# A change to a kernel

A Trainium2 kernel in raw Bass. Each change is traced through the code before it is run; then its result is given, and at the end why.

## The inputs

The reference program's inputs, by name, type and shape:

~~~text
x: float32 [32, 128, 128]
ctx_1024: float32 [32, 77, 128]
mask_Bx1xSxS2_ff1: float32 [32, 1, 128, 77]
L0_attn_Wq: float32 [128, 128]
L0_attn_Wk: float32 [128, 128]
L0_attn_Wv: float32 [128, 128]
L0_attn_Wo: float32 [128, 128]
L0_attn_gn_weight: float32 [128]
L0_attn_gn_bias: float32 [128]
L0_xattn_wq_w: float32 [128, 128]
L0_xattn_wq_b: float32 [128]
L0_xattn_wk_w: float32 [128, 128]
L0_xattn_wk_b: float32 [128]
L0_xattn_wv_w: float32 [128, 128]
L0_xattn_wv_b: float32 [128]
L0_xattn_wo_w: float32 [128, 128]
L0_xattn_wo_b: float32 [128]
L0_ffn_ln1_g: float32 [128]
L0_ffn_ln1_b: float32 [128]
L0_ffn_attn_w: float32 [128, 128]
L0_ffn_ln2_g: float32 [128]
L0_ffn_ln2_b: float32 [128]
L0_ffn_gate_w: float32 [8, 128]
L0_ffn_gate_proj: float32 [8, 512, 128]
L0_ffn_up_proj: float32 [8, 512, 128]
L0_ffn_down_proj: float32 [8, 128, 512]
L1_attn_W_write: float32 [128, 128]
L1_attn_W_read: float32 [128, 128]
L1_attn_decay: float32 []
L1_attn_log_alpha: float32 []
L1_xattn_Wq: float32 [128, 128]
L1_xattn_Wk: float32 [128, 128]
L1_xattn_Wv: float32 [128, 128]
L1_xattn_Wp: float32 [128, 128]
L1_xattn_bp: float32 [128]
L1_xattn_lq1: float32 [4]
L1_xattn_lk1: float32 [4]
L1_xattn_lq2: float32 [4]
L1_xattn_lk2: float32 [4]
L1_xattn_subln_w: float32 [8]
L1_ffn_Wg: float32 [8, 128]
L1_ffn_W1: float32 [8, 256, 128]
L1_ffn_W2: float32 [8, 128, 256]
L1_ffn_W3: float32 [8, 256, 128]
~~~

## The kernel

This version passes the check below. Parts that the changes do not touch are left out, as marked.

~~~python
import math
from contextlib import ExitStack
import concourse.bass as bass
import numpy as np
from concourse import mybir
F32 = mybir.dt.float32
ALU = mybir.AluOpType
ACT = mybir.ActivationFunctionType
AX = mybir.AxisListType
RMAX = bass.bass_isa.ReduceOp.max
P = 128
STOP = 6
class Engines:
# ... lines 14 to 16 left out
        self.queue = {e: [] for e in self.ORDER}
        self.progress, self.count, self.last = {}, {}, {}
    def sem(self, name):
        return self.ctx.enter_context(self.nc.semaphore(name))
    def stage(self, name):
        for e in self.ORDER[1:]:
            self.progress[e] = self.sem(f"{name}_{e}_done")
            self.count[e] = 0
    def do(self, engine, what, *waits, tell=True):
        step = [[w for w in waits if w is not None], what, None, 1]
        self.queue[engine].append(step)
        if not tell:
            return None
        self.count[engine] += 1
        step[2] = self.progress[engine]
        token = (self.progress[engine], self.count[engine])
        self.last[engine] = token
        return token
    def dma(self, engine, name, out, in_, *waits, **how):
        s = self.sem(f"{name}_landed")
        self.queue[engine].append([[w for w in waits if w is not None],
                                   lambda e: e.dma_start(out, in_, **how), s, 16])
        return (s, 16)
    def wait(self, engine, *waits):
        self.queue[engine].append([[w for w in waits if w is not None], None, None, 0])
    def join(self):
        ends = dict(self.last)
        for e in self.ORDER:
            self.wait(e, *[t for f, t in ends.items() if f != e])
    def emit(self, block):
        def body(name):
            def run(eng):
                seen = {}
                for waits, what, s, by in self.queue[name]:
# ... lines 51 to 63 left out
def build(nc, D, out):
    NB, S, C = D["x_tok"].shape[1], D["x_T"].shape[2], D["x_T"].shape[0]
    SK = D["ctx_T"].shape[2]
    GB = 4
    NG = NB // GB
    GN = GB * S
    EPS = 1e-5
    NE0, I0 = D["gate_T"].shape[1], D["gate_T"].shape[2]
    NE1, I1 = D["w1_T"].shape[1], D["w1_T"].shape[2]
    CAP = NB * S // NE1
    NEG = 1e9
    with ExitStack() as ctx:
        def sb(name, shape, dt=F32, scope=ctx):
            return scope.enter_context(nc.sbuf_tensor(name, shape, dt))
        E = Engines(nc, ctx)
        do = E.do
        ps = ctx.enter_context(nc.psum_tensor("ps", [P, 8, 512], F32))
        x_tok = sb("x_tok_sb", [P, NB, C])
        x_Tp = sb("x_T_sb", [P, NB * S + 8])
        x_T = x_Tp[:, 8:].rearrange("p (b t) -> p b t", b=NB)
# ... lines 84 to 88 left out
        rows = sb("rows_sb", [P, 3, P])
        gates = sb("gates_sb", [P, 2, 8])
        lams = sb("lams_sb", [P, 4, D["lams"].shape[2]])
        n_mats = D["mats"].shape[1]
        mats = sb("mats_sb", [P, n_mats, P])
        picks = sb("picks_sb", [P, D["picks"].shape[1]])
# ... lines 95 to 97 left out
        rstd = sb("rstd", [P, NB])
        minus_half = sb("minus_half", [P, P])
        EW = max(2 * NE0 * I0 + NE0 * I0, 2 * NE1 * I1 + NE1 * I1)
        expert_w = sb("expert_w", [P, EW])
        PJ = {n: i for i, n in enumerate(PROJ)}
# ... lines 103 to 109 stand in the diff
                for h in range(2)]
# ... lines 111 to 116 stand in the diff
        l_decay = E.dma("sync", "decay", decay_T[:, :, :], D["decay"])
# ... lines 118 to 123 stand in the diff
        gate_T = expert_w[:, 0:n0].rearrange("p (e i) -> p e i", e=NE0)
        up_T = expert_w[:, n0:2 * n0].rearrange("p (e i) -> p e i", e=NE0)
        down_T = expert_w[:, 2 * n0:3 * n0].rearrange("p (e k c) -> p e k c", e=NE0, c=C)
        l_moe0 = [E.dma("sync", "gate_T", gate_T, D["gate_T"]), E.dma("sync", "up_T", up_T, D["up_T"]),
# ... lines 128 to 133 stand in the diff
        def group(G):
            return slice(G * GB, (G + 1) * GB)
        def layer_stats(G, ready):
            t = ready
            for b in range(G * GB, (G + 1) * GB):
                t = do("vector", lambda e, b=b: e.bn_stats(stats[:, b, :], x_tok[:, b, :]), ready)
            for b in range(G * GB, (G + 1) * GB):
                t2 = do("vector", lambda e, b=b: e.bn_aggr(mv[:, b, :], stats[:, b, :]), t)
            g = group(G)
            t3 = do("gpsimd", lambda e: e.tensor_scalar(veps[:, g], mv[:, g, 1], EPS, None, ALU.add), t2)
            return do("gpsimd", lambda e: e.tensor_tensor(rstd[:, g], veps[:, g], minus_half[:, 0:GB], ALU.pow),
                      t3, t_half)
        def residual(G, summand, ready, times=1.0):
# ... lines 147 to 150 left out
        def normalize(G, ready, dst=None, *waits):
            dst = x_tok if dst is None else dst
            for i, b in enumerate(range(G * GB, (G + 1) * GB)):
                o = dst[:, b, :] if dst is x_tok else dst[:, i, :]
                t = do("vector", lambda e, b=b, o=o: e.tensor_scalar(
                    o, x_tok[:, b, :], mv[:, b, 0:1], rstd[:, b:b + 1], ALU.subtract, ALU.mult), ready, *waits)
            return t
        def turn(src, bank, *waits):
            for i in range(GB):
                t = do("tensor", lambda e, i=i, tile=src(i): e.transpose(ps[:, bank, i * S:(i + 1) * S], tile, ident),
                       *waits, l_mats, tell=i == GB - 1)
            return t
        def bank4(bank):
            return ps[:, bank, :].rearrange("p (b c) -> p b c", b=GB)
        def renew_xT(G, ready, bank, bank_free):
            t = turn(lambda i: x_tok[:, G * GB + i, :], bank, ready, bank_free)
            return do("scalar", lambda e: e.copy(x_T[:, group(G), :], bank4(bank)), t)
        def output():
# ... lines 169 to 174 stand in the diff
        NH, HD = 8, C // 8
        kT = sb("ret_kT", [P, 2, GN], scope=a_scope)
        qB = sb("ret_qB", [P, 2, 2, GN], scope=a_scope)
        vB = sb("ret_v", [P, 2, GB, 4, 2, 32], scope=a_scope)
        t_zero = do("gpsimd", lambda e: e.memset(vB[:, :, :, :, :, :], 0.0))
        aT = sb("ret_aT", [P, 3, 2, 2, S], scope=a_scope)
        yT = sb("ret_yT", [P, NB, S], scope=a_scope)
# ... lines 182 to 190 left out
        def ret_project(G, which):
# ... lines 192 to 204 left out
            else:
                for i in range(GB):
                    t = do("tensor", lambda e, i=i: e.matmul(ps[:, 7, i * S:(i + 1) * S], x_T[:, G * GB + i, :],
                                                             W("ret_v"), start=True, stop=True),
                           free7, tell=i == GB - 1)
                for i in range(GB):
                    flat = vB[:, s, i, :, :, :].rearrange("p g j c -> p g (j c)")
                    dst = bass.AP(tensor=flat.tensor, offset=flat.offset,
                                  ap=[list(flat.ap[0]), [64, 4], [48, 2], [1, HD]])
                    src = ps[:, 7, i * C:(i + 1) * C].rearrange("p (g j d) -> p g j d", g=4, d=HD)
# ... lines 215 to 231 left out
        def ret_values(u):
            b, h = divmod(u, 2)
            G, i = divmod(b, GB)
            bank = 4 + G % 2
# ... lines 236 to 247 left out
        def ret_turn(G):
            for b in range(G * GB, (G + 1) * GB):
                t3 = do("vector", lambda e, b=b: e.bn_stats(ystat[:, b, :], yT[:, b, :]), y_copied[G])
# ... lines 251 to 267 left out
        t3 = do("tensor", lambda e: e.matmul(ps[:, 6, 0:NB], headavg, ymv[:, :, 0], start=True, stop=True), t2)
# ... lines 269 to 280 left out
        for G in range(NG + 2):
# ... lines 282 to 298 left out
        def cross_attention(name, differential):
            scope = ExitStack()
            E.stage(name)
            NA = 2 if differential else 1
            NK = 4 * NA
            UH = 8
            VD = 8
            ND, NPB = 4, 6
# ... lines 307 to 339 left out
            def before(tokens, i):
                return tokens[i] if i >= 0 else None
            def project(G, which):
# ... lines 343 to 370 left out
                else:
# ... lines 372 to 376 left out
                    for i in range(GB):
# ... lines 378 to 383 left out
                        else:
                            bias = rows[0:SK, 0, :].rearrange("p (g j d) -> p g j d", g=4, d=VD)
                            free7 = do("vector", lambda e, dst=dst, src=src, bias=bias: e.tensor_tensor(
# ... lines 387 to 431 left out
            def normalizers(w):
# ... lines 433 to 435 left out
                for att in range(NA):
                    u = w * NA + att
                    l = sums[:, G % 2, att, i, 8 * half:8 * half + 8]
                    ts = do("vector", lambda e, u=u, l=l: e.tensor_reduce(l, pS[:, u % NPB, :, :], AX.X, ALU.add),
                            exp_done[u], before(c_done, G - 2))
                c0, c1 = coef[:, w % 2, :], coef[:, 2 + w % 2, :]
# ... lines 442 to 466 left out
            def values(w):
                nonlocal free6
                b, half = divmod(w, 2)
# ... lines 470 to 506 left out
            def context_out(G):
                nonlocal free7
                s = G % 2
                src = cN if differential else cT
                for i in range(GB):
                    t = do("tensor", lambda e, i=i: e.matmul(
                        ps[:, 7, i * C:(i + 1) * C], src[:, s, i * S:(i + 1) * S], W(name + "_o"),
                        start=True, stop=True), c_done[G], free7, tell=i == GB - 1)
                cT_used[s] = cN_used[s] = t
                b = rows[:, (2 if differential else 1):(3 if differential else 2), :].broadcast_to([P, GB, C])
                g = group(G)
                t2 = do("gpsimd", lambda e: e.tensor_tensor(x_tok[:, g, :], x_tok[:, g, :], b, ALU.add),
                        x_done[G], l_rows)
                E.wait("vector", t2)
                free7, pend[G] = residual(G, bank4(7), t)
            def finish(G):
# ... lines 523 to 528 stand in the diff
                neg_lam = sb(name + "_neg_lam", [P, 1], scope=scope)
                sub_w = sb(name + "_sub_w", [P, 1], scope=scope)
                for a in range(2):
                    ta = do("vector", lambda e, a=a: e.tensor_tensor(
                        lw[:, 4 * a:4 * a + 4], lams[:, 2 * a, :], lams[:, 2 * a + 1, :], ALU.mult), l_lams)
                for a in range(2):
                    tb = do("vector", lambda e, a=a: e.tensor_reduce(
                        lw[:, 8 + a:9 + a], lw[:, 4 * a:4 * a + 4], AX.X, ALU.add), ta)
                tc = do("scalar", lambda e: e.activation(lw[:, 10:12], lw[:, 8:10], ACT.Exp), tb)
# ... lines 538 to 550 left out
            for w in range(NW + per + LV):
# ... lines 552 to 564 left out
                if differential and G >= 1 and j == 4 and G - 1 < NG:
                    rms(G - 1)
                if G >= 1 and j == 6 and G - 1 < NG:
                    context_out(G - 1)
                if (G >= 1 and j == 7) and G - 1 < NG:
# ... lines 570 to 615 stand in the diff
            NT = 2 * NB + NE0
            NX = 4
            rows_d = nc.dram_tensor("moe_rows", (NB * S, C), F32, kind="Internal").ap()
            y_d = nc.dram_tensor("moe_y", (2 * NB * S, C), F32, kind="Internal").ap()
            hB = sb("moe_hB", [P, 3, GB, C], scope=scope)
            n1 = sb("moe_n", [P, 2, GB, C], scope=scope)
            n2 = sb("moe_n2", [P, 3, GB, C], scope=scope)
            nT = sb("moe_nT", [P, 2, GB, S], scope=scope)
            tT = sb("moe_tT", [P, 2, GN], scope=scope)
            lg = sb("moe_logits", [P, NB, NE0], scope=scope)
            free = [None] * 8
            xh_done, row_store = [None] * NG, [None] * NG
            l1_done, l2_done, n1_used, nT_used = [None] * NG, [None] * NG, [None] * 2, [None] * 2
            h_done, tT_used, n2_used = [None] * NG, [None] * 2, [None] * 3
            def stats_of(src, G, ready, *waits):
                for i in range(GB):
                    t = do("vector", lambda e, i=i, tile=src(i): e.bn_stats(stats[:, G * GB + i, :], tile), ready, *waits)
                for i in range(GB):
                    t2 = do("vector", lambda e, i=i: e.bn_aggr(mv[:, G * GB + i, :], stats[:, G * GB + i, :]), t)
                g = group(G)
                t3 = do("gpsimd", lambda e: e.tensor_scalar(veps[:, g], mv[:, g, 1], EPS, None, ALU.add), t2)
                return do("gpsimd", lambda e: e.tensor_tensor(rstd[:, g], veps[:, g], minus_half[:, 0:GB],
                                                              ALU.pow), t3, t_half)
            def normal(dst, src, G, ready, *waits):
                for i in range(GB):
                    b = G * GB + i
                    t = do("vector", lambda e, b=b, to=dst(i), tile=src(i): e.tensor_scalar(
                        to, tile, mv[:, b, 0:1], rstd[:, b:b + 1], ALU.subtract, ALU.mult), ready, *waits)
# ... lines 644 to 682 left out
            weight = sb("rt_weight", [P, 2, NB], scope=scope)
# ... lines 684 to 686 left out
            r_scope = ExitStack()
            wk = sb("rt_work", [P, 8, NB, NE0], scope=r_scope)
# ... lines 689 to 691 left out
            hi = sb("rt_hi", [P, 2, NB], scope=r_scope)
            lo = sb("rt_lo", [P, 2, NB], scope=r_scope)
# ... lines 694 to 697 left out
            hotL = sb("rt_hotL", [P, 8, P], mybir.dt.float16, scope=r_scope)
# ... lines 699 to 820 left out
            def before(tokens, i):
                return tokens[i] if i >= 0 else None
            gather_sem = [E.sem(f"gathered{i}") for i in range(NX)]
            scatter_sem = [E.sem(f"scattered{i}") for i in range(NX)]
            def gather(j):
                i = j % NX
                E.queue["gpsimd"].append([
                    [w for w in (t_src, before(xg_used, j - NX), *(row_store if j == 0 else ())) if w],
                    lambda e: e.indirect_dma_start(
                        out=xg[:, i, :], out_offset=None, in_=rows_d,
                        in_offset=bass.IndirectOffsetOnAxis(ap=src_i[:, j:j + 1], axis=0)),
                    gather_sem[i], 16])
                got[j] = (gather_sem[i], 16 * (j // NX + 1))
# ... lines 834 to 863 left out
            def tile_down(j):
# ... lines 865 to 873 left out
                E.queue["gpsimd"].append([[t2, t_dst], lambda e: e.indirect_dma_start(
                    out=y_d, out_offset=bass.IndirectOffsetOnAxis(ap=dst_i[:, j:j + 1], axis=0),
                    in_=yS[:, i, :], in_offset=None, bounds_check=2 * NB * S - 1, oob_is_err=False),
                    scatter_sem[i], 16])
                stored[j] = (scatter_sem[i], 16 * (j // NX + 1))
            for l in l_moe0:
                E.wait("tensor", l)
# ... lines 881 to 897 left out
            E.wait("sync", *stored[-NX:])
            y2 = sb("moe_y2", [P, 3, 2, GB, C], scope=scope)
            fin = [None] * NG
# ... lines 901 to 919 left out
        def memory():
# ... lines 921 to 923 left out
            w1 = expert_w[:, 0:n1].rearrange("p (e i) -> p e i", e=NE1)
            w3 = expert_w[:, n1:2 * n1].rearrange("p (e i) -> p e i", e=NE1)
            w2 = expert_w[:, 2 * n1:3 * n1].rearrange("p (e k c) -> p e k c", e=NE1, c=C)
            l_moe1 = [E.dma("sync", "w1_T", w1, D["w1_T"]), E.dma("sync", "w3_T", w3, D["w3_T"]),
                      E.dma("sync", "w2_T", w2, D["w2_T"])]
            wc = sb("mem_wc", [P, P], scope=scope)
            sm = sb("mem_scalars", [P, 6], scope=scope)
# ... lines 931 to 944 left out
            free = [None] * 8
            s_used, pend = [None] * 2, [None] * NG
            s_ready, v_ready = [None] * NG, [None] * NG
            for G in range(NG + 2):
                if G < NG:
# ... lines 950 to 955 left out
                    for i in range(GB):
                        c0 = 8 + (G * GB + i) * S
# ... lines 958 to 963 left out
                if G >= 1 and G - 1 < NG:
                    g = G - 1
                    s = g % 2
                    for i in range(GB):
                        t = do("tensor", lambda e, i=i, s=s: e.matmul(
                            ps[:, 4 + s, i * C:(i + 1) * C], sM[:, s, i, :], vC[:, s, i, :], start=True, stop=True),
                            s_ready[g], v_ready[g], free[4 + s], tell=i == GB - 1)
                    s_used[s] = t
                    free[4 + s], pend[g] = residual(g, bank4(4 + s), t, 2.0)
                if G >= 2:
                    g = G - 2
                    x_done[g] = normalize(g, pend[g])
            for g in range(NG):
                xT_done[g] = free[6 + g % 2] = renew_xT(g, x_done[g], 6 + g % 2, free[6 + g % 2])
            E.join()
            scope.close()
            return w1, w3, w2, l_moe1
# ... lines 981 to 1071 stand in the diff
            scope.close()
        if STOP >= 2:
            cross_attention("x0", False)
        if STOP >= 3:
            moe_top2()
        if STOP >= 4:
            got = memory()
        if STOP >= 5:
            cross_attention("x1", True)
        if STOP >= 6:
            expert_choice(*got)
        output()
        E.wait("sync", *stores)
# ... lines 1085 to 1088 left out
COLS = ["gn_w", "gn_b", "xq_b", "xk_b", "ln1_g", "ln1_b", "ln2_g", "ln2_b", "subln_w", "decay", "log_alpha"]
def constants(S, C):
    f = np.float32
    gam = (f(1.0) - np.exp(np.linspace(math.log(1 / 32), math.log(1 / 512), 8, dtype=f))).astype(np.float64)
    s, t = np.arange(S)[:, None], np.arange(S)[None, :]
    decay = np.stack([np.where(t >= s, g ** np.maximum(t - s, 0), 0.0) for g in gam], 1).astype(f)
# ... lines 1095 to 1105 stand in the diff
    import concourse.bacc as bacc
    from concourse.bass_utils import run_bass_kernel_spmd
    i = {k: np.asarray(v) for k, v in inputs.items()}
    B, S, C = i["x"].shape
# ... lines 1110 to 1115 stand in the diff
            i["L1_xattn_Wq"][order].T, i["L1_xattn_Wk"][order].T, i["L1_xattn_Wv"].T, i["L1_xattn_Wp"].T]
    rep = lambda v: np.broadcast_to(np.asarray(v).reshape(1, -1), (P, np.asarray(v).size))
    cols = [i["L0_attn_gn_weight"], i["L0_attn_gn_bias"], i["L0_xattn_wq_b"], i["L0_xattn_wk_b"],
            i["L0_ffn_ln1_g"], i["L0_ffn_ln1_b"], i["L0_ffn_ln2_g"], i["L0_ffn_ln2_b"],
            np.tile(i["L1_xattn_subln_w"], 16), rep(i["L1_attn_decay"])[:, 0], rep(i["L1_attn_log_alpha"])[:, 0]]
    chunked = lambda w: w.reshape(w.shape[0], C, -1, P).transpose(3, 0, 2, 1)
    data = {
        "x_tok": i["x"].transpose(1, 0, 2), "x_T": i["x"].transpose(2, 0, 1),
        "ctx_T": i["ctx_1024"].transpose(2, 0, 1), "mask": i["mask_Bx1xSxS2_ff1"][:, 0].transpose(1, 0, 2),
        "proj": np.stack(proj, 1), "cols": np.stack(cols, 1),
        "rows": np.stack([rep(i["L0_xattn_wv_b"]), rep(i["L0_xattn_wo_b"]), rep(i["L1_xattn_bp"])], 1),
        "gates": np.stack([i["L0_ffn_gate_w"].T, i["L1_ffn_Wg"].T], 1),
        "lams": np.stack([rep(i["L1_xattn_" + n]) for n in ("lq1", "lk1", "lq2", "lk2")], 1),
        "gate_T": i["L0_ffn_gate_proj"].transpose(2, 0, 1), "up_T": i["L0_ffn_up_proj"].transpose(2, 0, 1),
# ... lines 1130 to 1136 stand in the diff
    for name, a in data.items():
        a = np.ascontiguousarray(a)
        arrays[name] = a
        D[name] = nc.dram_tensor(name, a.shape, mybir.dt.from_np(a.dtype), kind="ExternalInput").ap()
    out = nc.dram_tensor("out", (S, B, C), F32, kind="ExternalOutput").ap()
    build(nc, D, out)
    r = run_bass_kernel_spmd(nc, [arrays], core_ids=[0])
    return np.ascontiguousarray(r.results[0]["out"].transpose(1, 0, 2))
~~~

## The check

Each version is built for the chip and then run in the instruction-level simulator with its race detector on. The run must end, and the outputs must be finite and agree with the reference within bounds. A version can fail by a data race, a semaphore race, a deadlock, NaN or inf, wrong values, a read of memory that it has not written, or a refusal by the build. The simulator fills memory that was never written with NaN and refuses most reads of bytes that still belong to an earlier tile. The race detector takes semaphore waits and drains, with what follows from them, as order. Queue order serves between TensorE's matmuls and transposes, except in the row-tile case below; on another engine it does not order a compute instruction's write after an earlier compute instruction's read, whatever the distance. It also counts as data races, when nothing orders them, two engines on one PSUM bank and 32-partition quadrant, reads included; two matmuls from different row tiles of one tiling mode into one bank and quadrant; and two Pool instructions in which different Q7 cores both read or both write the same 16 partitions, the cores being counted from each operand's start partition. A wait on an engine's compute instruction covers its earlier compute instructions. Most reads of SBUF or PSUM bytes last written under another tensor's name are refused, padding included.

## Change 1, to the kernel above

~~~diff
--- before.py
+++ after.py
@@ -103,7 +103,7 @@
         CO = {n: i for i, n in enumerate(COLS)}
         W = lambda n: proj[:, PJ[n], :]
         col = lambda n: cols[:, CO[n]:CO[n] + 1]
-        ident, headavg, diffs, causal, below, ones, mean8 = [mats[:, i, :] for i in range(7)]
+        ident, headavg, diffs, causal, below, ones, mean8, same, before16 = [mats[:, i, :] for i in range(9)]
         E.stage("start")
         l_proj = E.dma("sync", "proj", proj[:, :, :], D["proj"])
         l_xT = [E.dma("sync", f"x_T{h}", x_T[:, h * 16:h * 16 + 16, :], D["x_T"][:, h * 16:h * 16 + 16, :])
@@ -111,6 +111,7 @@
         l_picks = E.dma("sync", "picks", picks[:, :], D["picks"])
         l_cols = E.dma("sync", "cols", cols[:, :], D["cols"])
         l_mats = E.dma("sync", "mats", mats[:, :, :], D["mats"])
+        gate_pad = sb("gate_pad_sb", [P, D["gate_pad"].shape[1]])
         iota16 = sb("iota16", [P, P], mybir.dt.float16)
         a_scope = ExitStack()
         decay_T = sb("decay_T", [P, 8, S], scope=a_scope)
@@ -118,6 +119,7 @@
         l_xtok = E.dma("sync", "x_tok", x_tok[:, :, :], D["x_tok"])
         l_ctx = E.dma("sync", "ctx_T", ctx_T[:, :, :], D["ctx_T"])
         l_rows = E.dma("sync", "rows", rows[:, :, :], D["rows"])
+        l_gate_pad = E.dma("sync", "gate_pad", gate_pad[:, :], D["gate_pad"])
         l_gates = E.dma("sync", "gates", gates[:, :, :], D["gates"])
         l_lams = E.dma("sync", "lams", lams[:, :, :], D["lams"])
         n0 = NE0 * I0
@@ -128,6 +130,8 @@
                   E.dma("sync", "down_T", down_T, D["down_T"])]
         iotas = picks[:, 14:14 + P]
         tokens = picks[:, 14 + P:14 + P + NB // 2]
+        expert_of = picks[:, 30 + P:38 + P]
+        powers = picks[:, 38 + P:38 + P + 27]
         t_i16 = do("gpsimd", lambda e: e.tensor_copy(iota16[:, :], iotas), l_picks)
         t_half = do("gpsimd", lambda e: e.memset(minus_half[:, :], -0.5))
         t_pad = do("gpsimd", lambda e: e.memset(x_Tp[:, 0:8], 0.0))
@@ -169,6 +173,9 @@
             for G in range(NG):
                 stores.append(E.dma("sync", f"out{G}", out[:, group(G), :], x_tok[:, group(G), :], x_done[G]))
         stores = []
+        rows_d = nc.dram_tensor("choice_rows", (NB * S, C), F32, kind="Internal").ap()
+        sums_d = nc.dram_tensor("choice_sums", (NB * S, C), F32, kind="Internal").ap()
+        row_store, sum_store = [], []
         x_done = [l_xtok] * NG
         xT_done = [l_xT[G * GB // 16] for G in range(NG)]
         E.stage("retention")
@@ -523,6 +530,10 @@
                 nonlocal free7
                 x_done[G] = normalize(G, pend[G])
                 free7 = xT_done[G] = renew_xT(G, x_done[G], 7, free7)
+                if differential:
+                    for what, to, done in (("rows", rows_d, row_store), ("sums", sums_d, sum_store)):
+                        done.append(E.dma("sync", f"x1_{what}{G}", to[G * GN:(G + 1) * GN, :].rearrange(
+                            "(b t) c -> t b c", b=GB), x_tok[:, group(G), :], x_done[G]))
             if differential:
                 lam_init = 0.8 - 0.6 * math.exp(-0.3 * 4)
                 lw = sb(name + "_lw", [P, 12], scope=scope)
@@ -570,46 +581,6 @@
                     finish(G - 1)
             E.join()
             scope.close()
-        def experts(name, G, src_T, ready, gate, up, down, NE, NI, weight, hS, sG, acc, acc_ready, w_ready, st):
-            NC = NI // P
-            for ex in range(NE):
-                for c in range(NC):
-                    k = st["k"]
-                    st["k"] += 1
-                    bg, bu = (k % 3) * 2, (k % 3) * 2 + 1
-                    tg = do("tensor", lambda e, c=c, ex=ex, bg=bg: e.matmul(
-                        ps[:, bg, :], gate[:, ex, c * P:(c + 1) * P], src_T, start=True, stop=True),
-                        ready, st["free"][bg])
-                    tu = do("tensor", lambda e, c=c, ex=ex, bu=bu: e.matmul(
-                        ps[:, bu, :], up[:, ex, c * P:(c + 1) * P], src_T, start=True, stop=True),
-                        st["free"][bu])
-                    sl = k % 3
-                    st["free"][bg] = ts = do("scalar", lambda e, bg=bg, sl=sl: e.activation(
-                        sG[:, sl, :], ps[:, bg, :], ACT.Silu), tg, st["sg"][sl])
-                    hp = (ex % 2) * NC + c
-                    st["free"][bu] = st["sg"][sl] = th = do("vector", lambda e, bu=bu, sl=sl, hp=hp:
-                        e.tensor_tensor(hS[:, hp, :], sG[:, sl, :], ps[:, bu, :], ALU.mult),
-                        ts, tu, st["h"][ex % 2])
-                if st["todo"]:
-                    st["todo"].pop()()
-                def down_product(ex=ex, th=th):
-                    bank = 6 + st["y"] % 2
-                    st["y"] += 1
-                    for i in range(GB):
-                        for c in range(NC):
-                            t = do("tensor", lambda e, i=i, c=c: e.matmul(
-                                ps[:, bank, i * C:(i + 1) * C], hS[:, (ex % 2) * NC + c, i * S:(i + 1) * S],
-                                down[:, ex, c, :], start=c == 0, stop=c == NC - 1),
-                                th, st["free"][bank], tell=(i == GB - 1 and c == NC - 1))
-                    st["h"][ex % 2] = t
-                    for i in range(GB):
-                        t2 = do("vector", lambda e, i=i: e.scalar_tensor_tensor(
-                            acc[:, i, :], ps[:, bank, i * C:(i + 1) * C], weight(G * GB + i, ex), acc[:, i, :],
-                            ALU.mult, ALU.add), t, acc_ready, w_ready, st["acc"])
-                    st["acc"] = st["free"][bank] = t2
-                st["todo"].append(down_product)
-        def new_state():
-            return {"k": 0, "y": 0, "free": [None] * 8, "sg": [None] * 3, "h": [None] * 2, "todo": [], "acc": None}
         def moe_top2():
             scope = ExitStack()
             E.stage("moe")
@@ -981,91 +952,257 @@
         def expert_choice(w1, w3, w2, l_moe1):
             scope = ExitStack()
             E.stage("choice")
-            NS = NB * NE1
+            JR = P // NE1
+            TW = NB * S // JR
+            BJ = TW // S
             K = 26
-            scS = sb("ch_scores", [P, NE1, NB], scope=scope)
-            wk = sb("ch_work", [P, 6, NE1, NB], scope=scope)
-            sm = sb("ch_small", [P, 16, NE1], scope=scope)
-            half = sb("ch_halves", [P, K + 1], scope=scope)
-            wgt = sb("ch_weights", [P, NE1, NB], scope=scope)
-            hS = sb("ch_h", [P, 4, GN], scope=scope)
-            sG = sb("ch_s", [P, 3, GN], scope=scope)
-            for b in range(NB):
-                t = do("tensor", lambda e, b=b: e.matmul(ps[:, 0, b * 8:b * 8 + 8], x_T[:, b, :], gates[:, 1, :],
-                                                         start=True, stop=True), tell=b == NB - 1)
+            TILES = CAP // P
+            LO, HI = 32, CAP // 32
+            FAR = 3.0e38
+            F16 = mybir.dt.float16
             v = lambda f, *w: do("vector", f, *w)
-            p = lambda f, *w: do("gpsimd", f, *w)
-            a = v(lambda e: e.tensor_copy(scS[:, :, :].rearrange("p e b -> p b e"),
-                                          ps[:, 0, 0:NS].rearrange("p (b e) -> p b e", b=NB)), t)
-            S_ = scS[:, :, :]
-            r_ = lambda i: sm[:, i, :]
-            bc = lambda x: x.unsqueeze(2).broadcast_to([P, NE1, NB])
-            a1 = v(lambda e: e.tensor_reduce(r_(0), S_, AX.X, ALU.max), a)
-            a2 = v(lambda e: e.tensor_reduce(r_(1), S_, AX.X, ALU.max, apply_absolute_value=True), a)
-            m1 = p(lambda e: e.partition_all_reduce(r_(2), r_(0), P, RMAX), a1)
-            m2 = p(lambda e: e.partition_all_reduce(r_(3), r_(1), P, RMAX), a2)
-            lo, hi, mid, mx, big = r_(4), r_(5), r_(6), r_(2), r_(3)
-            a3 = v(lambda e: e.tensor_reduce(sm[:, 7, 0:1], big, AX.X, ALU.max), m2)
-            a4 = v(lambda e: e.tensor_scalar(lo, big, 0.0, sm[:, 7, 0:1], ALU.mult, ALU.subtract), a3)
-            a5 = v(lambda e: e.tensor_scalar(hi, lo, -1.001, 1e-30, ALU.mult, ALU.add), a4)
-            a6 = v(lambda e: e.tensor_scalar(half[:, 0:1], sm[:, 7, 0:1], 1.0, None, ALU.mult), a5)
+            pe = lambda f, *w: do("tensor", f, *w)
+            r_scope = ExitStack()
+            idx_i = sb("ch_token", [P, NE1 * TILES], mybir.dt.int32, scope=scope)
+            edge = sb("ch_edge", [P, NE1 + 2], scope=scope)
+            rsum = sb("ch_rsum", [P, NE1], scope=scope)
+            sA = sb("ch_scores", [P, TW], scope=r_scope)
+            fl = sb("ch_flags", [P, 6, TW], scope=r_scope)
+            eS = sb("ch_exp", [P, TW], scope=r_scope)
+            one = sb("ch_ones", [P, TW], scope=r_scope)
+            junk = sb("ch_junk", [P, TW], F16, scope=r_scope)
+            same16 = sb("ch_same", [P, P], F16, scope=r_scope)
+            cnt = sb("ch_count", [P, 1], F16, scope=r_scope)
+            mids = sb("ch_mids", [P, K + 1], scope=r_scope)
+            half = sb("ch_halves", [P, K + 1], scope=r_scope)
+            nhalf = sb("ch_minus_halves", [P, K + 1], scope=r_scope)
+            step = sb("ch_step", [P, 2], scope=r_scope)
+            rm = sb("ch_row_max", [P, 2], scope=r_scope)
+            row = sb("ch_rows", [1, P + NE1 + 2], scope=r_scope)
+            side = sb("ch_side", [P, 2, K], scope=r_scope)
+            sm = sb("ch_small", [P, 12], scope=r_scope)
+            per_e = sb("ch_per_expert", [P, NE1], scope=r_scope)
+            rk_i = sb("ch_rank_i", [P, 2, NB, NE1], mybir.dt.int32, scope=r_scope)
+            rk = sb("ch_rank", [P, 2, NB * NE1], F16, scope=r_scope)
+            tok16 = sb("ch_tok16", [P, NB // 2], F16, scope=r_scope)
+            hotL = sb("ch_hotL", [P, NB * NE1, LO], F16, scope=r_scope)
+            hotH = sb("ch_hotH", [P, NB * NE1, HI], F16, scope=r_scope)
+            inv = sb("ch_inv", [P, 4, 2, HI], scope=r_scope)
+            for j in range(JR):
+                t = pe(lambda e, j=j: e.matmul(ps[:, 0, 0:TW], gate_pad[:, JR - 1 - j:JR - 1 - j + P],
+                                               x_T[:, BJ * j:BJ * (j + 1), :], start=j == 0, stop=j == JR - 1),
+                       l_gate_pad)
+            t_one = do("gpsimd", lambda e: e.memset(one[:, :], 1.0))
+            t_same = do("gpsimd", lambda e: e.tensor_copy(same16[:, :], same))
+            t_tok = do("gpsimd", lambda e: e.tensor_copy(tok16[:, :], tokens))
+            a = v(lambda e: e.tensor_copy(sA[:, :], ps[:, 0, 0:TW]), t)
+            a = v(lambda e: e.tensor_reduce(rm[:, 0:1], sA[:, :], AX.X, ALU.max), a)
+            a = v(lambda e: e.tensor_reduce(rm[:, 1:2], sA[:, :], AX.X, ALU.max, apply_absolute_value=True), a)
+            for i in range(2):
+                t = pe(lambda e, i=i: e.transpose(ps[0:1, 1, i * P:(i + 1) * P], rm[:, i:i + 1], ident), a)
+            a = v(lambda e: e.tensor_reduce(row[:, P + NE1 + 1:P + NE1 + 2],
+                                            ps[0:1, 1, 0:P].rearrange("p (e j) -> p e j", e=NE1)[:, 0, :],
+                                            AX.X, ALU.max), t)
+            a = v(lambda e: e.tensor_reduce(row[:, P:P + NE1], ps[0:1, 1, 0:P].rearrange("p (e j) -> p e j", e=NE1),
+                                            AX.X, ALU.max), a)
+            a = v(lambda e: e.tensor_scalar(row[:, P:P + NE1], row[:, P:P + NE1], -1.0, None, ALU.mult), a)
+            a = v(lambda e: e.tensor_reduce(row[:, P + NE1:P + NE1 + 1], ps[0:1, 1, P:2 * P], AX.X, ALU.max), a)
+            a = v(lambda e: e.tensor_copy(row[:, 0:P].rearrange("p (e j) -> p e j", e=NE1),
+                                          row[:, P:P + NE1].unsqueeze(2).broadcast_to([1, NE1, JR])), a)
+            t = pe(lambda e: e.matmul(ps[:, 2, 0:NE1 + 1], ones[0:1, :], row[0:1, P:P + NE1 + 1],
+                                      start=True, stop=True), a)
+            t = pe(lambda e: e.matmul(ps[:, 2, NE1 + 1:NE1 + 2], row[0:1, 0:P], ones[0:1, 0:1],
+                                      start=True, stop=True), a)
+            a = t_edge = v(lambda e: e.tensor_copy(edge[:, :], ps[:, 2, 0:NE1 + 2]), t)
+            big = edge[:, NE1:NE1 + 1]
+            t_exp = do("scalar", lambda e: e.activation(eS[:, :], sA[:, :], ACT.Exp, bias=edge[:, NE1 + 1:NE1 + 2]), a)
+            v(lambda e: e.memset(mids[:, 0:1], 0.0))
+            v(lambda e: e.tensor_scalar(half[:, :], powers, big, None, ALU.mult), a)
+            a = v(lambda e: e.tensor_scalar(nhalf[:, :], powers, big, -1.0, ALU.mult, ALU.mult), a)
             for k in range(K):
-                a6 = v(lambda e, k=k: e.tensor_scalar(half[:, k + 1:k + 2], half[:, k:k + 1], 0.5, None, ALU.mult), a6)
-            cur = v(lambda e: e.tensor_scalar(mid, lo, half[:, 0:1], None, ALU.add), a6)
-            hdone = None
-            for k in range(K):
-                g = v(lambda e: e.tensor_tensor(wk[:, 0, :, :], S_, bc(mid), ALU.is_ge), cur)
-                g = v(lambda e: e.tensor_reduce(r_(8), wk[:, 0, :, :], AX.X, ALU.add), g)
-                g = do("tensor", lambda e: e.matmul(ps[:, 1, 0:NE1], ones, r_(8), start=True, stop=True), g)
-                g1 = v(lambda e: e.tensor_scalar(r_(9), ps[:, 1, 0:NE1], float(CAP), 1e30, ALU.is_ge, ALU.mult), g, hdone)
-                g2 = v(lambda e, k=k: e.tensor_scalar(r_(10), ps[:, 1, 0:NE1], float(CAP), half[:, k:k + 1],
-                                                      ALU.is_ge, ALU.mult), g)
-                h1 = v(lambda e: e.tensor_tensor(r_(11), mid, r_(9), ALU.add), g1)
-                g3 = v(lambda e: e.tensor_tensor(lo, lo, r_(10), ALU.add), g2)
-                h2 = v(lambda e: e.tensor_tensor(hi, hi, r_(11), ALU.min), h1)
-                cur = v(lambda e, k=k: e.tensor_scalar(mid, lo, half[:, k + 1:k + 2], None, ALU.add), g3, h1)
-            a = h2
-            sure, tied = wk[:, 1, :, :], wk[:, 2, :, :]
-            a = v(lambda e: e.tensor_tensor(sure, S_, bc(hi), ALU.is_ge), a, cur)
-            a = v(lambda e: e.tensor_tensor(tied, S_, bc(lo), ALU.is_ge), a)
-            a = v(lambda e: e.tensor_tensor(tied, tied, sure, ALU.subtract), a)
-            a = v(lambda e: e.tensor_reduce(r_(8), sure, AX.X, ALU.add), a)
-            t1 = do("tensor", lambda e: e.matmul(ps[:, 2, 0:NE1], ones, r_(8), start=True, stop=True), a)
-            t2 = do("tensor", lambda e: e.matmul(ps[:, 3, 0:NS], below, tied, start=True, stop=True), a)
-            t3 = do("tensor", lambda e: e.matmul(ps[:, 4, 0:NS], ones, tied, start=True, stop=True), a)
-            a = v(lambda e: e.tensor_scalar(r_(12), ps[:, 2, 0:NE1], -1.0, float(CAP), ALU.mult, ALU.add), t1)
-            v3 = lambda ap: ap.rearrange("p (e b) -> p e b", e=NE1)
-            z = v(lambda e: e.memset(wk[:, 3:5, :, :], 0.0), a)
-            a = v(lambda e: e.tensor_copy(wk[:, 3, :, 1:NB], v3(ps[:, 4, 0:NS])[:, :, 0:NB - 1]), t3, z)
-            src, dst, sh = 3, 4, 1
-            while sh < NB:
-                a = v(lambda e, s=src, d=dst, sh=sh: e.tensor_tensor(
-                    wk[:, d, :, sh:NB], wk[:, s, :, sh:NB], wk[:, s, :, 0:NB - sh], ALU.add), a)
-                a = v(lambda e, s=src, d=dst, sh=sh: e.tensor_copy(wk[:, d, :, 0:sh], wk[:, s, :, 0:sh]), a)
-                src, dst, sh = dst, src, sh * 2
-            a = v(lambda e, s=src: e.tensor_tensor(wk[:, 5, :, :], wk[:, s, :, :], v3(ps[:, 3, 0:NS]), ALU.add), a, t2)
-            a = v(lambda e: e.tensor_tensor(wk[:, 0, :, :], wk[:, 5, :, :], bc(r_(12)), ALU.is_lt), a)
-            a = v(lambda e: e.tensor_tensor(wk[:, 5, :, :], wk[:, 0, :, :], tied, ALU.mult), a)
-            a = v(lambda e: e.tensor_tensor(wk[:, 1, :, :], wk[:, 5, :, :], sure, ALU.add), a)
-            c = v(lambda e: e.tensor_tensor(wk[:, 0, :, :], S_, bc(mx), ALU.subtract), a, m1)
-            c = do("scalar", lambda e: e.activation(wk[:, 2, :, :], wk[:, 0, :, :], ACT.Exp), c)
-            c = v(lambda e: e.tensor_tensor(wk[:, 5, :, :], wk[:, 2, :, :], wk[:, 1, :, :], ALU.mult), c)
-            c = v(lambda e: e.tensor_reduce(r_(8), wk[:, 5, :, :], AX.X, ALU.add), c)
-            c = do("tensor", lambda e: e.matmul(ps[:, 5, 0:NE1], ones, r_(8), start=True, stop=True), c)
-            c = v(lambda e: e.reciprocal(r_(9), ps[:, 5, 0:NE1]), c)
-            c = v(lambda e: e.tensor_tensor(wgt[:, :, :], wk[:, 5, :, :], bc(r_(9)), ALU.mult), c)
+                g = v(lambda e, k=k: e.tensor_scalar(junk[:, :], sA[:, :], mids[:, k:k + 1], 0.0, ALU.is_ge, ALU.add,
+                                                     accum_out=cnt[:, :]), a)
+                g = pe(lambda e, k=k: e.matmul(ps[:, 3, k:k + 1], same16[:, :], cnt[:, :], start=True, stop=True),
+                       g, t_same)
+                g = v(lambda e, k=k: e.tensor_scalar(step[:, 0:1], ps[:, 3, k:k + 1], float(CAP), half[:, k:k + 1],
+                                                     ALU.is_ge, ALU.mult), g)
+                a = v(lambda e, k=k: e.scalar_tensor_tensor(mids[:, k + 1:k + 2], step[:, 0:1], mids[:, k:k + 1],
+                                                            nhalf[:, k + 1:k + 2], ALU.add, ALU.add), g)
+            lo, hi = sm[:, 0:1], sm[:, 1:2]
+            g = v(lambda e: e.tensor_scalar(side[:, 0, :], ps[:, 3, 0:K], float(CAP), -FAR, ALU.is_lt, ALU.mult), a)
+            g1 = v(lambda e: e.tensor_scalar(side[:, 1, :], ps[:, 3, 0:K], float(CAP), FAR, ALU.is_ge, ALU.mult), a)
+            g = v(lambda e: e.tensor_tensor(side[:, 0, :], side[:, 0, :], mids[:, 0:K], ALU.add), g)
+            g1 = v(lambda e: e.tensor_tensor(side[:, 1, :], side[:, 1, :], mids[:, 0:K], ALU.add), g1)
+            g = v(lambda e: e.tensor_reduce(lo, side[:, 0, :], AX.X, ALU.max), g)
+            a = v(lambda e: e.tensor_reduce(hi, side[:, 1, :], AX.X, ALU.min), g1)
+            sure, tied, upto, sel, rank = [fl[:, i, :] for i in range(5)]
+            a = v(lambda e: e.tensor_scalar(sure, sA[:, :], hi, 0.0, ALU.is_ge, ALU.add, accum_out=sm[:, 2:3]), a)
+            a = v(lambda e: e.scalar_tensor_tensor(tied, sA[:, :], lo, sure, ALU.is_ge, ALU.subtract), a, g)
+            a = v(lambda e: e.tensor_tensor_scan(upto, one[:, :], tied, 0.0, ALU.mult, ALU.add), a, t_one)
+            t = pe(lambda e: e.matmul(ps[:, 4, 0:1], same, sm[:, 2:3], start=True, stop=False), a)
+            t = pe(lambda e: e.matmul(ps[:, 4, 0:1], before16, upto[:, TW - 1:TW], start=False, stop=True), a)
+            a = v(lambda e: e.tensor_scalar(sm[:, 3:4], ps[:, 4, 0:1], -1.0, float(CAP), ALU.mult, ALU.add), t)
+            a = v(lambda e: e.scalar_tensor_tensor(upto, upto, sm[:, 3:4], tied, ALU.is_le, ALU.mult), a)
+            a = t_sel = v(lambda e: e.tensor_tensor(sel, upto, sure, ALU.add), a)
+            a = v(lambda e: e.tensor_tensor_scan(rank, one[:, :], sel, 0.0, ALU.mult, ALU.add), a)
+            t = pe(lambda e: e.matmul(ps[:, 4, 1:2], before16, rank[:, TW - 1:TW], start=True, stop=True), a)
+            a = v(lambda e: e.tensor_copy(sm[:, 4:5], ps[:, 4, 1:2]), t)
+            a = v(lambda e: e.scalar_tensor_tensor(rank, rank, sm[:, 4:5], sel, ALU.add, ALU.mult), a)
+            for h in range(BJ):
+                t = pe(lambda e, h=h: e.transpose(ps[:, 5, h * P:(h + 1) * P], rank[:, h * S:(h + 1) * S], ident), a)
+            rank_T = ps[:, 5, 0:BJ * P].rearrange("p (h e j) -> p j h e", h=BJ, j=JR)
+            r0, r1 = rk_i[:, 0, :, :], rk_i[:, 1, :, :]
+            fl0, fl1 = [rk_i[:, i, :, :].rearrange("p b e -> p (b e)") for i in range(2)]
+            for h in range(BJ):
+                a = v(lambda e, h=h: e.tensor_scalar(
+                    r0.rearrange("p (j h) e -> p j h e", h=BJ)[:, :, h, :], rank_T[:, :, h, :], -1.0, None, ALU.add), t)
+            g = v(lambda e: e.tensor_single_scalar(fl1, fl0, 5, ALU.arith_shift_right), a)
+            g1 = v(lambda e: e.tensor_single_scalar(fl0, fl0, LO - 1, ALU.bitwise_and), g)
+            g = v(lambda e: e.tensor_copy(rk[:, 1, :], fl1), g)
+            g1 = v(lambda e: e.tensor_copy(rk[:, 0, :], fl0), g1)
+            HB = NB // 2
+            EH = 4
+            for hf in range(2):
+                w = slice(hf * HB * NE1, (hf + 1) * HB * NE1)
+                n = HB * NE1
+                gh = v(lambda e, w=w: e.tensor_tensor(
+                    hotH[:, w, :], iota16[:, 0:HI].unsqueeze(1).broadcast_to([P, n, HI]),
+                    rk[:, 1, w].unsqueeze(2).broadcast_to([P, n, HI]), ALU.is_equal), g)
+                gl = v(lambda e, w=w: e.tensor_tensor(
+                    hotL[:, w, :], iota16[:, 0:LO].unsqueeze(1).broadcast_to([P, n, LO]),
+                    rk[:, 0, w].unsqueeze(2).broadcast_to([P, n, LO]), ALU.is_equal), g1)
+                hv = hotH[:, w, :].rearrange("p (b e) i -> p b (e i)", b=HB)
+                gh = do("gpsimd", lambda e, hv=hv: e.tensor_tensor(
+                    hv, hv, tok16[:, :].unsqueeze(2).broadcast_to([P, HB, NE1 * HI]), ALU.mult), gh, t_tok)
+                for q in range(NE1 // EH):
+                    c0 = (q * 2 + hf) * EH * HI
+                    for b in range(HB):
+                        r = (hf * HB + b) * NE1 + q * EH
+                        t = pe(lambda e, b=b, c0=c0, r=r: e.matmul(
+                            ps[:, 6, c0:c0 + EH * HI], hotL[:, r:r + EH, :].rearrange("p e i -> p (e i)"),
+                            hotH[:, r:r + EH, :].rearrange("p e i -> p (e i)"), start=b == 0, stop=b == HB - 1),
+                            gh, gl)
+            part = ps[:, 6, 0:4 * EH * HI].rearrange("p (q f e i) -> p f q e i", q=2, f=2, e=EH)
+            for x in range(EH):
+                a = v(lambda e, x=x: e.tensor_copy(inv[32 * x:32 * x + 32, 0:2, :, :],
+                                                   part[32 * x:32 * x + 32, :, :, x, :]), t)
+            A, B_, C_, D_ = [inv[:, i, :, :].rearrange("p q i -> p (q i)") for i in range(4)]
+            a = v(lambda e: e.tensor_scalar(C_, B_, 0.0, float(HB * S), ALU.is_gt, ALU.mult), a)
+            a = v(lambda e: e.tensor_tensor(A, A, B_, ALU.add), a)
+            a = v(lambda e: e.scalar_tensor_tensor(D_, C_, -1.0, A, ALU.add, ALU.add), a)
+            where = inv[:, 3, :, :].rearrange("p q (t u) -> p q u t", u=P // LO)
+            for x in range(EH):
+                for u in range(P // LO):
+                    dst = ps[LO * u:LO * u + LO, 7, 0:NE1 * TILES].rearrange("p (q x t) -> p q x t", q=2, x=EH)
+                    t = pe(lambda e, x=x, u=u, dst=dst: e.matmul(
+                        dst[:, :, x, :], ident[:, LO * x:LO * x + LO], where[:, :, u, :], start=True, stop=True), a)
+            t_idx = a = v(lambda e: e.tensor_copy(idx_i[:, :], ps[:, 7, 0:NE1 * TILES]), t)
+            a = v(lambda e: e.scalar_tensor_tensor(fl[:, 5, :], eS[:, :], 1.0, sel, ALU.mult, ALU.mult,
+                                                   accum_out=sm[:, 5:6]), a, t_exp)
+            a = v(lambda e: e.tensor_scalar(per_e[:, :], expert_of, sm[:, 5:6], None, ALU.mult), a)
+            t = pe(lambda e: e.matmul(ps[:, 4, 8:8 + NE1], ones, per_e[:, :], start=True, stop=True), a)
+            t_rsum = v(lambda e: e.reciprocal(rsum[:, :], ps[:, 4, 8:8 + NE1]), t)
             E.join()
-            st = new_state()
+            r_scope.close()
+            NC = I1 // P
+            NXG, NY = 4, 2
+            xg = sb("ch_x", [P, NXG, TILES, C], scope=scope)
+            xgT = sb("ch_xT", [P, NE1, CAP], scope=scope)
+            gS = sb("ch_g", [P, 2, NC, CAP], scope=scope)
+            hS = sb("ch_h", [P, 2, NC, CAP], scope=scope)
+            yS = sb("ch_y", [P, NY, TILES, C], scope=scope)
+            wS = sb("ch_w", [P, NE1, TILES], scope=scope)
+            bfree = [None] * 8
+            got, xT_ready, xT_read, h_ready, h_used, g_used = [[None] * NE1 for _ in range(6)]
+            logit = [None] * NE1
+            gather_sem = [E.sem(f"choice_gathered{i}") for i in range(NXG)]
+            scatter_sem = E.sem("choice_scattered")
+            all_tiles = 16 * TILES
+            def before(tokens, i):
+                return tokens[i] if i >= 0 else None
+            def gather(x):
+                for i in range(TILES):
+                    n = x * TILES + i
+                    E.queue["gpsimd"].append([
+                        [w for w in (t_idx, before(xT_read, x - NXG), *(row_store if x == 0 else ())) if w],
+                        lambda e, n=n, i=i: e.indirect_dma_start(
+                            out=xg[:, x % NXG, i, :], out_offset=None, in_=rows_d,
+                            in_offset=bass.IndirectOffsetOnAxis(ap=idx_i[:, n:n + 1], axis=0)),
+                        gather_sem[x % NXG], 16])
+                got[x] = (gather_sem[x % NXG], all_tiles * (x // NXG + 1))
+            def turn_x(x):
+                for i in range(TILES):
+                    t = pe(lambda e, i=i: e.transpose(ps[:, 4, i * P:(i + 1) * P], xg[:, x % NXG, i, :], ident),
+                           got[x], bfree[4])
+                xT_read[x] = t
+                bfree[4] = xT_ready[x] = do("scalar", lambda e: e.copy(xgT[:, x, :], ps[:, 4, :]), t)
+            def slot_scores(x):
+                for i in range(TILES):
+                    n = (x * TILES + i) * NE1
+                    t = pe(lambda e, i=i, n=n: e.matmul(ps[:, 5, n:n + NE1], xgT[:, x, i * P:(i + 1) * P],
+                                                        gates[:, 1, :], start=True, stop=True), xT_ready[x])
+                logit[x] = t
+            def slot_weights():
+                for x in range(NE1):
+                    src = ps[:, 5, x * TILES * NE1:(x + 1) * TILES * NE1].rearrange("p (i e) -> p i e", e=NE1)
+                    t = do("scalar", lambda e, x=x, src=src: e.activation(
+                        wS[:, x, :], src[:, :, x], ACT.Exp, bias=edge[:, x:x + 1]), logit[NE1 - 1])
+                return t
+            def gate_up(x):
+                for c in range(NC):
+                    bg, bu = 2 * c, 2 * c + 1
+                    tg = pe(lambda e, c=c, bg=bg: e.matmul(ps[:, bg, :], w1[:, x, c * P:(c + 1) * P], xgT[:, x, :],
+                                                           start=True, stop=True), xT_ready[x], bfree[bg])
+                    tu = pe(lambda e, c=c, bu=bu: e.matmul(ps[:, bu, :], w3[:, x, c * P:(c + 1) * P], xgT[:, x, :],
+                                                           start=True, stop=True), bfree[bu])
+                    bfree[bg] = ts = do("scalar", lambda e, c=c, bg=bg: e.activation(
+                        gS[:, x % 2, c, :], ps[:, bg, :], ACT.Silu), tg, before(h_ready, x - 2))
+                    bfree[bu] = th = v(lambda e, c=c, bu=bu: e.tensor_tensor(
+                        hS[:, x % 2, c, :], gS[:, x % 2, c, :], ps[:, bu, :], ALU.mult),
+                        ts, tu, before(h_used, x - 2))
+                h_ready[x] = th
+            def down(x):
+                bank = 6 + x % 2
+                for i in range(TILES):
+                    for c in range(NC):
+                        t = pe(lambda e, i=i, c=c: e.matmul(
+                            ps[:, bank, i * C:(i + 1) * C], hS[:, x % 2, c, i * P:(i + 1) * P], w2[:, x, c, :],
+                            start=c == 0, stop=c == NC - 1), h_ready[x], bfree[bank])
+                h_used[x] = t
+                for i in range(TILES):
+                    t2 = v(lambda e, i=i: e.tensor_scalar(
+                        yS[:, x % NY, i, :], ps[:, bank, i * C:(i + 1) * C], wS[:, x, i:i + 1], rsum[:, x:x + 1],
+                        ALU.mult, ALU.mult), t, t_weights, (scatter_sem, all_tiles * (x - NY + 1)) if x >= NY else None)
+                    n = x * TILES + i
+                    E.queue["gpsimd"].append([
+                        [t2, *([(scatter_sem, all_tiles * x)] if x else sum_store)],
+                        lambda e, n=n, i=i: e.indirect_dma_start(
+                            out=sums_d, out_offset=bass.IndirectOffsetOnAxis(ap=idx_i[:, n:n + 1], axis=0),
+                            in_=yS[:, x % NY, i, :], in_offset=None, compute_op=ALU.add),
+                        scatter_sem, 16])
+                bfree[bank] = t2
+            for l in l_moe1:
+                E.wait("tensor", l)
+            for x in range(NXG):
+                gather(x)
+            for x in range(NE1):
+                turn_x(x)
+                if x + NXG < NE1:
+                    gather(x + NXG)
+                slot_scores(x)
+            t_weights = slot_weights()
+            for x in range(NE1 + 1):
+                if x < NE1:
+                    gate_up(x)
+                if x >= 1:
+                    down(x - 1)
             fin = [None] * NG
+            done = [(scatter_sem, all_tiles * NE1)]
             for G in range(NG + 1):
                 if G < NG:
-                    st["acc"] = x_done[G]
-                    for l in l_moe1:
-                        E.wait("tensor", l)
-                    experts("choice", G, x_T[:, group(G), :], None, w1, w3, w2, NE1, I1,
-                            lambda b, ex: wgt[:, ex, b:b + 1], hS, sG, x_tok[:, group(G), :], x_done[G], c, st)
-                    st["todo"].pop()()
-                    fin[G] = layer_stats(G, st["acc"])
+                    l = E.dma("sync", f"sum{G}", x_tok[:, group(G), :],
+                              sums_d[G * GN:(G + 1) * GN, :].rearrange("(b t) c -> t b c", b=GB), *done)
+                    fin[G] = layer_stats(G, l)
                 if G >= 1:
                     g = G - 1
                     x_done[g] = normalize(g, fin[g])
@@ -1095,11 +1232,13 @@
     p = np.arange(P)
     headavg = (p[:, None] // 16 == p[None, :] // 16) / 16.0
     mats = np.stack([np.eye(P), headavg, np.maximum(t - 1 - s, 0), (t > s) & (s > 0), s < t, np.ones((P, P)),
-                     (p[:, None] // 8 == p[None, :] // 8) / 8.0],
+                     (p[:, None] // 8 == p[None, :] // 8) / 8.0, p[:, None] // 16 == p[None, :] // 16,
+                     (p[:, None] // 16 == p[None, :] // 16) & (p[:, None] < p[None, :])],
                     1).astype(f)
     picks = np.concatenate([(p[:, None] % 32) // 16 == np.arange(2), (p[:, None] % 32) // 8 == np.arange(4),
                             (p[:, None] % 32) // 4 == np.arange(8), np.broadcast_to(p, (P, P)),
-                            p[:, None] + 1 + P * np.arange(16)],
+                            p[:, None] + 1 + P * np.arange(16), p[:, None] // 16 == np.arange(8),
+                            np.broadcast_to(0.5 ** np.arange(27), (P, 27))],
                            1).astype(f)
     return decay, mats, picks
 def kernel(**inputs):
@@ -1110,6 +1249,8 @@
     order = np.array([(a * 16 + 4 * g + j) * 4 + d for g in range(4) for a in range(2) for j in range(4)
                       for d in range(4)])
     decay, mats, picks = constants(S, C)
+    gate_pad = np.zeros((C, 15 + P), i["L1_ffn_Wg"].dtype)
+    gate_pad[:, 15::16] = i["L1_ffn_Wg"].T
     proj = [i["L0_attn_Wq"].T, i["L0_attn_Wk"].T, i["L0_attn_Wv"].T, i["L0_attn_Wo"].T,
             i["L0_xattn_wq_w"], i["L0_xattn_wk_w"], i["L0_xattn_wv_w"], i["L0_xattn_wo_w"],
             i["L0_ffn_attn_w"].T, i["L1_attn_W_write"], i["L1_attn_W_read"].T,
@@ -1130,7 +1271,7 @@
         "down_T": chunked(i["L0_ffn_down_proj"]),
         "w1_T": i["L1_ffn_W1"].transpose(2, 0, 1), "w3_T": i["L1_ffn_W3"].transpose(2, 0, 1),
         "w2_T": chunked(i["L1_ffn_W2"]),
-        "decay": decay, "mats": mats, "picks": picks,
+        "gate_pad": gate_pad, "decay": decay, "mats": mats, "picks": picks,
     }
     nc = bacc.Bacc("TRN2", target_bir_lowering=False, num_devices=1)
     arrays, D = {}, {}
~~~

### Trace

**Step 1, the hunks in order.**
- Constants: `mats` gains `same` and `before16` (9 matrices), `picks` gains `expert_of` and `powers`, and `gate_pad` is a new [P,143] load.
- Prologue: DRAM tensors `choice_rows` and `choice_sums`.
- `finish` in x1: two sync DMAs per group copy `x_tok` to both.
- `experts` and `new_state` are removed.
- `expert_choice`: routing in `r_scope` (banks 0 to 7), then gather, FFN and accumulating scatter (banks 0 to 7, `gather_sem` ×4, `scatter_sem`), then a reload of `x_tok`.

**Step 2, sizes and constants.** `tokens` spans 16 columns = NB//2, so NB=32. With S=C=128: NG=8, NE1=8, CAP=512, JR=16, TW=256, BJ=2, TILES=4, HI=16. `picks` was 14+128+16=158 wide; `expert_of` is 158:166 and `powers` 166:193, matching the appended 8 and 27 columns. `gate_pad[:, 15::16]` of 143 columns gives 15,31,…,127, eight columns. Slice 15-j puts expert e in column 16e+j, so the 16 accumulating matmuls fill row 16e+j with the scores of blocks 2j, 2j+1; other rows add zero. Start is set on j=0 only and nothing else opens a group in bank 0.

**Step 3, do the two x1 stores race with `x_tok`?** They wait on `x_done[G]`, the last normalize of that group. The next writer of those bytes is the `sum{G}` DMA, which waits on `scatter_sem` 512. The first scatters wait on `sum_store`, and the gpsimd queue waited on `row_store` before them at `gather(0)`. So both reads precede the reload. `moe_top2` assigns its own `rows_d` and `row_store`, so the names do not mix.

**Step 4, maxima and edges.** `rm` holds max and absolute max per row; two transposes put them on partition 0 of bank 1. `row[:,128:136]` becomes −max per expert, column 136 the largest magnitude, and 0:128 the per-row copy. Column 137 is written and then unused. Matmuls with K=1 fill `ps[:,2,0:9]` and column 9; both use the same row tile, and the second start clears bits, not data. `edge` reads 0:10, all written. The `exp` bias is column 9, per partition −max of its expert.

**Step 5, the bisection.** k=0: mid 0, count to `cnt`, matmul with `same16` into column 0, `step` = big if count≥512. The next mid is mid+step−big/2, thus ±big/2. k=25 writes `mids[:,26]` from `nhalf[:,26]`; both have 27 columns. Is `cnt` overwritten while TensorE reads it? The next write waits on `a`, which waited on `step`, which waited on the matmul. The unwaited `mids` memset and `half` precede `nhalf`, whose token the loop awaits. `cnt` is fp16, but a row count is at most 256, exact. Whether the builder objects to an fp16 accumulator output is not shown; the Trainium skill only says that accumulator reads reject int32. This remains a residual risk.

Afterwards `lo` is the largest mid with count ≥512, `hi` the smallest below; ±3e38 is finite in fp32. Bank 3 columns 0:26 are all written, and no matmul is writing there then.

**Step 6, selection and rank.** `upto` scans `tied`; `before16` supplies earlier rows' totals and `same` the sure total, one accumulation group with start then no start. The quota test and the second scan give rank 1 to 512, 0 elsewhere. Transposes land token s on the partition, column h·128+16e+j, and `r0` stores at block 2j+h. Unselected become −1: shift gives −1, which matches no `iota16` value. `fl0` is masked in place only after the shift's token.

**Step 7, inversion.** For hf=0, `r` runs over b·8+q·4; `hotL` [P,128] against `hotH` [P,64], into columns (q·2+hf)·64 of bank 6, 256 columns in all. The `part` rearrangement has the same (q f e i) order. Token numbers up to 2048 are exact in fp16. Pool multiplies `hotH` in place after `gh`; TensorE waits on the Pool token and `gl`. Can the four groups of a bank clear one another? They run one after another to completion, so clearing bits harms nothing finished. `C_` is 2048 where the second half holds the token, and D is the token minus 1 in 0..4095.

The last matmuls write quadrant u of bank 7, K=128, hence one row tile and different column tiles. Column q·16+x·4+t is e·4+t, the `n` later used. All 128 partitions × 32 columns are written before `idx_i` is copied.

**Step 8, freed memory.** `E.join()` precedes `r_scope.close()`. Gathers into `xg` come from gpsimd, which waited on vector, scalar and tensor there. The `choice` buffers peak near 45 KiB per partition beside large but unstrained residents; 224 KiB is not close.

**Step 9, gathers.** `gather(0..3)` each use their own semaphore, 4×16=64. `gather(4)` waits on `xT_read[0]`, a transpose that waited for 64, so its increments start after that wait; target 128. Transposes fill bank 4, and the scalar copy frees it. Bank 5 receives n=0..255, and `slot_weights` reads after `logit[7]`, with `edge[:, x]` as bias. No engine meets TensorE in a bank.

**Step 10, FFN trips.** x=0: banks 0 to 3, freed by scalar and vector tokens. x=2: `gS` slot 0 waits on `h_ready[0]`, and `hS` on `h_used[0]`, set by `down(0)` in trip 1. x=7 is alike, then trip 8 runs `down(7)`. Banks 6/7 wait on `bfree`. `yS` is PSUM input with two fp32 pointer scalars, legal. For x=2 it waits for `scatter_sem` 64, expert 0's four scatters.

**Step 11, is `scatter_sem` ambiguous?** Expert x's scatters are issued only after 64x, so just four DMAs are in flight, and 64(x+1) needs all four in full. Their rows are distinct tokens of one expert, so no accumulate overlaps another; the next expert waits. The Trainium skill requires both: unique indices, and waiting before accumulating on the same bytes. Accumulate on gpsimd is SWDGE, legal. No cycle arises: vector at x needs scatters x−2, queued earlier on gpsimd.

**Step 12, the end.** The reload waits for 512, `layer_stats` waits on the DMA token. `sums_d` began as `x_tok`, so the residual is included.

**Step 13, weighing.** No fault was found. The riskiest new access is the accumulating scatter into `sums_d`, closed by `[(scatter_sem, all_tiles * x)] if x else sum_store`. What remains open is the fp16 accumulator and the meaning of `accum_out` on `scalar_tensor_tensor`, which no printed line settles. The forecast is a pass.

Verdict before the run: it passes the check (chance of passing: 79 in 100).

### Result

The version passed the check.

## Why change 1 passed

A near version failed with a semaphore race:

~~~text
SemaphoreRace: PE (I-8929) waits for semaphore $196 choice_gathered0 >= 16, which can be met by Pool (I-16904) (incremented it to 16) and also by Pool (I-16940) (incremented it to 64): on hardware the wait may pass after either.
~~~

From that version to this one (the hunks that bear on the fault; 2 others are left out):

~~~diff
--- before.py
+++ after.py
@@ -1116,6 +1116,7 @@
             got, xT_ready, xT_read, h_ready, h_used, g_used = [[None] * NE1 for _ in range(6)]
             logit = [None] * NE1
-            gather_sem = [E.sem(f"choice_gathered{i}") for i in range(TILES)]
-            scatter_sem = [E.sem(f"choice_scattered{i}") for i in range(TILES)]
+            gather_sem = [E.sem(f"choice_gathered{i}") for i in range(NXG)]
+            scatter_sem = E.sem("choice_scattered")
+            all_tiles = 16 * TILES
             def before(tokens, i):
                 return tokens[i] if i >= 0 else None
@@ -1128,10 +1129,10 @@
                             out=xg[:, x % NXG, i, :], out_offset=None, in_=rows_d,
                             in_offset=bass.IndirectOffsetOnAxis(ap=idx_i[:, n:n + 1], axis=0)),
-                        gather_sem[i], 16])
-                got[x] = [(s, 16 * (x + 1)) for s in gather_sem]
+                        gather_sem[x % NXG], 16])
+                got[x] = (gather_sem[x % NXG], all_tiles * (x // NXG + 1))
             def turn_x(x):
                 for i in range(TILES):
                     t = pe(lambda e, i=i: e.transpose(ps[:, 4, i * P:(i + 1) * P], xg[:, x % NXG, i, :], ident),
-                           got[x][i], bfree[4])
+                           got[x], bfree[4])
                 xT_read[x] = t
                 bfree[4] = xT_ready[x] = do("scalar", lambda e: e.copy(xgT[:, x, :], ps[:, 4, :]), t)
~~~

The weak place is the gather prefetch. `for x in range(NXG): gather(x)` puts sixteen indirect DMAs in flight before any transpose, because `before(xT_read, x - NXG)` is None for experts 0 to 3.

In the near version the semaphore was chosen by tile, `gather_sem[i]`, with target `16 * (x + 1)`. Tile 0 of experts 0, 1, 2 and 3 therefore all raised `choice_gathered0`, to 16, 32, 48 and 64, and expert 0's transpose waited for 16. The message shows that wait met by the increment to 16 and also by the one to 64. The deciding rule is a DMA page's: engines finish independently, so with two DMAs in flight on one semaphore a later one's partial counts can satisfy an earlier one's wait.

Here `gather_sem[x % NXG]` gives each in-flight expert its own semaphore. Four tiles still share it, but `all_tiles * (x // NXG + 1)` asks for all four: 64 for expert 0, and nothing else in flight can add to it. Expert 4 reuses the semaphore only after `xT_read[0]`, a transpose that itself waited for 64, and its target is 128.

The scatters likewise have one expert's four DMAs in flight, gated by `(scatter_sem, all_tiles * x)`. The near message does not name them.

The trace in hindsight. The forecast was right. Step 9 decided it: it gave experts 0 to 3 separate semaphores, counted 4×16=64 and placed expert 4's increments after the wait for 64. Step 11 did the same for the scatters, 64 per expert, and step 12 waits for 512 at the end. Step 13 ranked the scatter as the riskiest access, while the near run broke at the gather; both were closed. Step 8's "large but unstrained residents" was a guess, since many resident tensors are left out; its 45 KiB is about right. The pass settles, for this build and simulator, the open doubts over the fp16 `accum_out` and `accum_out` on `scalar_tensor_tensor`; no run on a chip is shown.

To carry over. When a change prefetches several DMAs, list every DMA that can be in flight on each semaphore at each wait: the target must need in full each of them that is not ordered after the wait or after the increments that the wait counts, and the next user of that semaphore must be ordered after one or the other.
